# A change to a kernel

A Trainium2 kernel in raw Bass. Each change is traced through the code before it is run; then its result is given, and at the end why.

## The inputs

From the reference program:

~~~python
kernel_name = 'mk_flamingo_gated_d4_seqx_r8_41e615'
~~~

The reference program's inputs, by name, type and shape:

~~~text
x: float32 [4, 256, 256]
ctx_1024: float32 [4, 256, 128]
fside_BxSx2_0: float32 [4, 256, 2]
fside_BxS2xS2_0: float32 [4, 256, 256]
g_xattn: float32 [4]
g_ffn: float32 [4]
L0_xattn_in_proj_w: float32 [256, 128]
L0_xattn_conv_w: float32 [256, 4]
L0_xattn_conv_b: float32 [256]
L0_xattn_x_proj_w: float32 [40, 256]
L0_xattn_dt_proj_w: float32 [256, 8]
L0_xattn_dt_proj_b: float32 [256]
L0_xattn_A_log: float32 [256, 16]
L0_xattn_D: float32 [256]
L0_ffn_A: float32 [8, 64, 256]
L0_ffn_B: float32 [8, 256, 64]
L0_ffn_Wr: float32 [8, 256]
L0_ffn_br: float32 [8]
L1_xattn_Wq: float32 [256, 2048]
L1_xattn_Wk: float32 [128, 2048]
L1_xattn_Wv: float32 [128, 2048]
L1_xattn_Wo: float32 [2048, 256]
L1_xattn_gq: float32 [128]
L1_xattn_gk: float32 [128]
L1_ffn_w_gate: float32 [1024, 256]
L1_ffn_w_up: float32 [1024, 256]
L1_ffn_w_down: float32 [256, 1024]
L2_xattn_Wq: float32 [256, 256]
L2_xattn_Wkv: float32 [128, 512]
L2_xattn_Wout: float32 [256, 256]
L2_xattn_bout: float32 [256]
L2_ffn_gate_w: float32 [8, 256]
L2_ffn_w_up: float32 [8, 1024, 256]
L2_ffn_w_down: float32 [8, 256, 512]
L3_ffn_gate_w: float32 [256, 768]
L3_ffn_up_w: float32 [256, 768]
L3_ffn_down_w: float32 [768, 256]
L3_ffn_gate_scale: float32 [768]
L3_ffn_up_scale: float32 [768]
L3_ffn_down_scale: float32 [256]
~~~

## The kernel

This version passes the check below. Parts that the changes do not touch are left out, as marked.

~~~python
from contextlib import ExitStack
import numpy as np
import concourse.bass as bass
from concourse import mybir
ALU = mybir.AluOpType
ACT = mybir.ActivationFunctionType
AX = mybir.AxisListType
F32 = mybir.dt.float32
BF16 = mybir.dt.bfloat16
F16 = mybir.dt.float16
P = 128
NB, SEQ, DM = 4, 256, 256
NT = NB * SEQ // P
NTOK = NB * SEQ
DC = DM // P
CTX = 128
HALF = 512
# ... lines 18 to 29 left out
class Core:
    def __init__(self, nc, ctx, dram):
        self.nc, self.dram = nc, dram
        sb = lambda name, shape, dt=F32: ctx.enter_context(nc.sbuf_tensor(name, shape, dt))
        self.X = sb("X", [P, NT, DM])
        self.xn = sb("xn", [P, NT, DM])
        self.xnT = sb("xnT", [P, DC, NTOK])
        self.stats = sb("stats", [P, NT, 6])
        self.meanvar = sb("meanvar", [P, NT, 2])
        self.rstd = sb("rstd", [P, NT])
# ... lines 40 to 44 left out
        self.bank = ctx.enter_context(nc.psum_tensor("bank", [P, 8, HALF], F32))
        self.past = []
        self.xn_rows, self.x_rows = (nc.dram_tensor(n, [NTOK + P, DM], F32).ap() for n in ("moe_xn_rows", "moe_x_rows"))
        self.dump_zero = nc.alloc_semaphore(name="dump_zero")
        self.blank = sb("blank", [P, DM])
    def hold_ternary(self, ctx):
        sb = lambda name, shape, dt=F32: ctx.enter_context(self.nc.sbuf_tensor(name, shape, dt))
# ... lines 52 to 54 left out
        sb = lambda name, shape, dt=F32: ctx.enter_context(self.nc.sbuf_tensor(name, shape, dt))
# ... lines 56 to 65 left out
        sb = lambda name, shape, dt=F32: ctx.enter_context(self.nc.sbuf_tensor(name, shape, dt))
        self.wup, self.wdn = sb("wup", [P, 8, DC * 2 * HALF]), sb("wdn", [P, 8, HALF // P * DM])
    def hold_rounded(self, ctx):
        sb = lambda name, shape, dt=F32: ctx.enter_context(self.nc.sbuf_tensor(name, shape, dt))
# ... lines 70 to 77 left out
class Stage:
    def __init__(self, core, name):
        self.core, self.nc, self.name = core, core.nc, name
# ... lines 81 to 95 left out
    def sb(self, name, shape, dt=F32):
        return self.stack.enter_context(self.nc.sbuf_tensor(f"{self.name}_{name}", shape, dt))
# ... lines 98 to 100 left out
    def look_ahead(self):
        self.ahead_stats, self.ahead_aggr, self.ahead_root = (self.sem(n) for n in ("ahead_stats", "ahead_aggr", "ahead_root"))
    def ahead_stats_of(self, dve, tiles):
        c = self.core
        for t in tiles:
            dve.bn_stats(c.stats[:, t, :], c.X[:, t, :]).then_inc(self.ahead_stats, 1)
    def ahead_aggr_of(self, dve, tiles):
        c = self.core
        for t in tiles:
            dve.wait_ge(self.ahead_stats, t + 1)
            dve.bn_aggr(c.meanvar[:, t, :], c.stats[:, t, :]).then_inc(self.ahead_aggr, 1)
    def ahead_roots(self, act):
        c = self.core
        for h in range(2):
            cols = slice(h * NT // 2, (h + 1) * NT // 2)
            act.wait_ge(self.ahead_aggr, (h + 1) * NT // 2)
            act.activation(c.rstd[:, cols], c.meanvar[:, cols, 1], ACT.Sqrt, bias=c.eps[:, 0:1]).then_inc(self.ahead_root, 1)
    def ahead_reciprocal(self, dve, h):
        cols = slice(h * NT // 2, (h + 1) * NT // 2)
        dve.wait_ge(self.ahead_root, h + 1)
        dve.reciprocal(self.core.rstd[:, cols], self.core.rstd[:, cols])
    def normalise_vector(self, dve):
        c = self.core
        for t in range(NT):
            dve.tensor_scalar(c.xn[:, t, :], c.X[:, t, :], c.meanvar[:, t, 0:1], c.rstd[:, t:t + 1],
                              ALU.subtract, ALU.mult).then_inc(self.xn_ready, 1)
    def norm_vector(self, dve, complete=None):
# ... lines 128 to 137 left out
        for h, tiles in enumerate(halves):
# ... lines 139 to 142 left out
            for t in tiles:
                dve.tensor_scalar(c.xn[:, t, :], c.X[:, t, :], c.meanvar[:, t, 0:1], c.rstd[:, t:t + 1],
                                  ALU.subtract, ALU.mult).then_inc(self.xn_ready, 1)
# ... lines 146 to 153 left out
    def norm_root_half(self, act, h):
# ... lines 155 to 157 left out
        act.activation(c.rstd[:, cols], c.meanvar[:, cols, 1], ACT.Sqrt, bias=c.eps[:, 0:1]).then_inc(self.root_done, 1)
# ... lines 159 to 161 left out
    def norm_bring(self, act):
        c = self.core
        for h in range(2):
            act.wait_ge(self.turned, 4 * (h + 1))
            for k in range(DC):
                act.copy(c.xnT[:, k, h * HALF:(h + 1) * HALF], c.bank[:, 2 * k + h, :]).then_inc(self.xnT_ready, 1)
    def norm_scalar(self, act):
        self.norm_root(act)
        self.norm_bring(act)
# ... lines 171 to 179 left out
def stage_ssm(core):
    nc, d = core.nc, core.dram
    NS, TAPS, DR = 16, 4, 8
    CC = 2
    XR = 2 * NS + DR
# ... lines 185 to 193 stand in the diff
        starts = np.cumsum((0,) + widths).tolist()
        conv_w, conv_b, dt_b, skip, a_log, w_x = (chan[:, :, a:a + w] for a, w in zip(starts, widths))
        raw_gates = s.sb("raw_gates", [P, 8])
        a_neg = s.sb("a_neg", [P, CC, NS])
        w_dt2, w_xT = s.sb("w_dt2", [DR, CC * P]), s.sb("w_xT", [DR, CC * P])
# ... lines 199 to 205 stand in the diff
        b_row = s.sb("b_row", [P, NROW, NTOK])
        drive = s.sb("drive", [P, NDRIVE, NTOK])
        state = s.sb("state", [P, 2, CC, NTOK])
        seen = s.sb("seen", [P, NSEEN, HALF])
        small, is_small = s.sb("small", [P, CC, NTOK]), s.sb("is_small", [P, CC, NTOK])
        series = conv
        z_turned = s.sb("z_turned", [P, NT // 2, HALF])
        gated = s.sb("gated", [P, NT // 2, HALF])
        b_spill = nc.dram_tensor("ssm_b_spill", [NS, NTOK], F32).ap()
# ... lines 215 to 224 stand in the diff
        gate = core.gates[:, 0:1]
# ... lines 226 to 238 stand in the diff
            @block.sync
            def _(sp):
                sp.dma_start(w_in[:, :], d["l0x_in"]).then_inc(S["in_s"], 16)
                sp.dma_start(ctxT[:, :], d["ctxT"]).then_inc(S["in_s"], 16)
# ... lines 243 to 250 left out
                for rows in (core.xn_rows, core.x_rows):
                    sp.dma_start(rows[NTOK:NTOK + P, :], core.blank[:, :]).then_inc(core.dump_zero, 16)
                sp.wait_ge(S["rows_ready"], 1)
                sp.dma_start(b_spill, x_rows[0:NS, :]).then_inc(S["b_spilled"], 16)
# ... lines 255 to 268 stand in the diff
                                         ctxT[:, h * HALF:(h + 1) * HALF], start=True, stop=True)
                    last.then_inc(S["in_done"], 1)
                def steps_in(o, k):
                    for h in range(2):
                        last = pe.matmul(bank[:, DT_BANK[o] + h, :], w_c[:, k, o * P:(o + 1) * P],
                                         u[:, k, h * HALF:(h + 1) * HALF], start=k == 0, stop=k == CC - 1,
                                         skip_group_check=True)
                    if k == CC - 1:
                        last.then_inc(S["dt_done"], 1)
                pe.wait_ge(S["blank_set"], 1)
                keep_busy(5)
                pe.wait_ge(S["in_s"], 2 * 16)
                for k in range(CC):
# ... lines 282 to 299 left out
                for h in range(2):
                    for k in range(CC):
                        last = pe.matmul(bank[0:2 * NS, 2 + h, :], w_x[:, k, 0:2 * NS], u[:, k, h * HALF:(h + 1) * HALF],
                                         start=k == 0, stop=k == CC - 1, skip_group_check=True)
                last.then_inc(S["rows_done"], 1)
                pe.wait_ge(S["diag_ready"], CC)
                def skip_term(r):
                    for t in (2 * r, 2 * r + 1):
                        for k in range(CC):
                            at = t % 2 * DM + k * P
                            pe.matmul(bank[:, 4 + r, at:at + P], u[:, k, t * P:(t + 1) * P], skip_diag[:, k, :],
                                      start=t % 2 == 0 and k == 0, stop=False, skip_group_check=True)
                skip_term(0)
                skip_term(1)
                pe.wait_ge(S["rows_ready"], 1)
                for t in range(NT):
# ... lines 316 to 337 stand in the diff
                    last.then_inc(S["turned_round"], 1)
# ... lines 339 to 350 stand in the diff
                    act.wait_ge(S["in_done"], k + 1)
                    act.activation(two(conv[:, k, :]), bank[:, 2 * k:2 * k + 2, :], ACT.Identity,
                                   scale=conv_w[:, k, TAPS - 1:TAPS]).then_inc(S["tapped"], 1)
                def input_of(k):
                    act.wait_ge(S["conv_done"], k + 1)
                    act.activation(u[:, k, :], conv[:, k, :], ACT.Silu, bias=conv_b[:, k, :]).then_inc(S["u_ready"], 1)
                act.preload_act_table_set("silu_and_others")
                act.wait_ge(S["w_s"], 2 * 16)
                for k in range(CC):
                    tap(k)
                act.wait_ge(S["x_turned"], 1)
                act.copy(w_xT[:, :], bank[0:DR, 4, 0:CC * P]).then_inc(S["w_xT_ready"], 1)
                act.wait_ge(S["chained"], 1)
                act.copy(w_c[:, :, :], bank[:, 5, :].rearrange("p (k n) -> p k n", k=CC)).then_inc(S["w_c_ready"], 1)
                input_of(0)
# ... lines 366 to 403 stand in the diff
                    if n == 0:
                        act.wait_ge(S["delta_ready"], k + 1)
                    if i >= 2:
                        act.wait_ge(S["scanned"], i - 1)
                    act.activation(batches(bank[:, h, :])[:, :, 1:SEQ], batches(delta[:, k, h * HALF:(h + 1) * HALF])[:, :, 1:SEQ],
                                   ACT.Exp, scale=a_neg[:, k, n:n + 1]).then_inc(S["decay_ready"], 1)
                def weigh(n, r):
                    act.wait_ge(S["turned_round"], place[n, r] + 1)
                    await_count(act, S["gathered"], 4 * n + r - NSEEN + 1)
                    if (n, r) == (0, 0):
                        act.wait_ge(S["c_ready"], 1)
                    for j in range(2):
                        last = act.activation(seen[:, (4 * n + r) % NSEEN, j * DM:(j + 1) * DM],
# ... lines 417 to 443 stand in the diff
                pool.wait_ge(S["w_s"], 2 * 16)
                pool.wait_ge(S["ident_s"], 16)
# ... lines 446 to 474 stand in the diff
                def chain(ins):
                    steps[0] += 1
                    ins.then_inc(S["step"], 1)
# ... lines 478 to 484 stand in the diff
                    raw = bank[:, 2 * k:2 * k + 2, :].rearrange("p h (b n) -> p (h b) n", b=2)
                    for back in range(1, TAPS):
                        j = TAPS - 1 - back
                        late = out[:, :, back:SEQ]
                        ins = dve.scalar_tensor_tensor(late, raw[:, :, 0:SEQ - back], conv_w[:, k, j:j + 1], late, ALU.mult, ALU.add)
# ... lines 490 to 494 left out
                    dve.bn_stats(core.stats[:, t, :], core.X[:, t, :]).then_inc(s.stats_done, 1)
                for t in range(NT):
                    dve.wait_ge(s.stats_done, t + 1)
# ... lines 498 to 530 stand in the diff
                    dve.tensor_tensor_scan(state[:, n % 2, k, half], bank[:, h, :], drive[:, m % NDRIVE, half], 0.0,
                                           ALU.mult, ALU.add).then_inc(S["scanned"], 1)
                def weigh(n, r):
                    dve.wait_ge(S["turned_round"], place[n, r] + 1)
                    await_count(dve, S["gathered"], 4 * n + r - NSEEN + 1)
                    if n == 0:
                        dve.wait_ge(S["c_ready"], 1)
                    dve.tensor_tensor(two(seen[:, (4 * n + r) % NSEEN, :]), two(bank[:, ring((n, r)), :]),
                                      c_cols[:, n, 2 * r:2 * r + 2].unsqueeze(2).to_broadcast([P, 2, DM]), ALU.mult
                                      ).then_inc(S["dve_emptied"], 1)
# ... lines 541 to 556 stand in the diff
    chain(dve.tensor_tensor(rank, rank, rank8, ALU.mult))
    chain(dve.tensor_reduce(top, rank, AX.X, ALU.max))
    chain(dve.tensor_tensor(hot, rank, wide(top), ALU.is_equal))
def stage_lora_moe(core):
    nc, d = core.nc, core.dram
    NE, RANK = 8, 64
    ER = NE * RANK
    JC = ER // P
    with core.stage("lora") as s:
        wA, wB, wR = s.sb("wA", [P, DC, ER]), s.sb("wB", [P, JC, DM]), s.sb("wR", [P, DC, 32])
        bias, rank8 = s.sb("bias", [P, NE]), s.sb("rank8", [P, NE])
        lg, e8, rank, hot = (s.sb(n, [P, NT, NE]) for n in ("lg", "e8", "rank", "hot"))
        m1, emax, top, total, coef = (s.sb(n, [P, NT]) for n in ("m1", "emax", "top", "total", "coef"))
# ... lines 570 to 572 left out
        NW = DC * BIT_FF
        raw = [s.sb("raw0", [P, NW]), s.sb("raw1", [P, NW]), core.raw_in]
# ... lines 575 to 579 left out
        sums, sums_out = s.sem("sums"), s.sem("sums_out")
        loaded, padded, l_summed, l_brought, logits, shifted, exps, chained = (s.sem(n) for n in (
            "loaded", "padded", "l_summed", "l_brought", "logits", "shifted", "exps", "chained"))
        core.vo_in = s.sem("vo_in")
# ... lines 584 to 588 left out
        bank = core.bank
        lgp = bank[:, 4, 0:2 * P].rearrange("p (h j r) -> p j h r", h=2, j=4)[:, :, :, 0:NE]
        gate = core.gates[:, 4:5]
        with nc.Block() as block:
# ... lines 593 to 612 left out
            def _(pe):
# ... lines 614 to 628 left out
                def turn(t):
                    pe.wait_ge(masked, t + 1)
                    if t >= 2:
                        pe.wait_ge(hT_ready, t - 1)
                    for j in range(JC):
                        last = pe.transpose(bank[:, 2 + t % 2, j * P:(j + 1) * P], hm[:, t % 2, j * P:(j + 1) * P],
                                            core.ident[:, :])
                    last.then_inc(h_turned, 1)
# ... lines 637 to 649 left out
                for t in range(NT):
# ... lines 651 to 658 left out
                    if t == 3:
                        pe.wait_ge(sums, 3)
# ... lines 661 to 663 left out
            def _(act):
                junk = core.wvo[:, :, :].rearrange("p h n -> p (h n)")
                wk_flat, ctxT_flat = core.wk_half[:, 0, :, :].rearrange("p h n -> p (h n)"), core.ctxT_half[:, 0, :]
                def weigh(src, kind, k):
                    cols = slice(k * NTOK, (k + 1) * NTOK)
                    act.wait_ge(sizes_clear, 1)
                    await_count(act, weighed, (0, 2, 3)[kind] + k)
                    act.activation(junk[:, cols], src[:, cols], ACT.Square, scale=2.0 ** -20,
                                   accum_out=sizes[:, 4 * kind + k:4 * kind + k + 1]).then_inc(weighed, 1)
# ... lines 673 to 679 stand in the diff
                act.activation(e8[:, :, :], lg[:, :, :], ACT.Exp).then_inc(exps, 1)
                for t in range(NT):
                    act.wait_ge(h_turned, t + 1)
                    if t >= 2:
                        act.wait_ge(out_done, t - 1)
                    act.copy(hmT[:, t % 2, :, :], bank[:, 2 + t % 2, :]).then_inc(hT_ready, 1)
                    if t == 1:
                        act.wait_ge(half_in[0], 16)
                        weigh(core.wk_in, 0, 0)
                    if t == 2:
                        weigh(core.wk_in, 0, 1)
# ... lines 691 to 700 left out
                    if t == 6:
                        act.wait_ge(sized, 1)
                        act.activation(core.half_power[:, :], size[:, :], ACT.Sqrt, scale=2.0 ** 40).then_inc(rooted, 1)
# ... lines 704 to 713 left out
            @block.vector
            def _(dve):
                links = [0]
                def chain(ins):
# ... lines 718 to 724 stand in the diff
                dve.wait_ge(logits, 1)
                chain(dve.tensor_tensor(lg[:, :, :].rearrange("p (j h) e -> p j h e", h=2), lgp,
                                        bias[:, :].unsqueeze(1).unsqueeze(1).to_broadcast([P, NT // 2, 2, NE]), ALU.add))
                chain(dve.tensor_reduce(m1[:, :], lg[:, :, :], AX.X, ALU.max))
                dve.tensor_tensor(lg[:, :, :], lg[:, :, :], wide(m1[:, :]), ALU.subtract).then_inc(shifted, 1)
# ... lines 730 to 732 left out
                one_hot_max(dve, s, chain, e8[:, :, :], emax[:, :], mid(rank8[:, :]), rank[:, :, :], top[:, :], hot[:, :, :])
# ... lines 734 to 740 left out
                def half_scales():
                    power, scale = core.half_power[:, :], core.half_scale[:, :]
# ... lines 743 to 746 left out
                    dve.tensor_scalar(scale, scale, HALF_TOP, None, ALU.mult).then_inc(half_ready, 1)
# ... lines 748 to 785 left out
def stage_attention_16(core):
    nc, d = core.nc, core.dram
    NH, HD = 16, 128
# ... lines 789 to 792 left out
    with core.stage("a16") as s:
# ... lines 794 to 809 left out
        bias = s.sb("bias", [P, 2, 2])
# ... lines 811 to 821 left out
        S = {n: s.sem(n) for n in names}
        bank = core.bank
        gate = core.gates[:, 1:2]
# ... lines 825 to 835 left out
        with nc.Block() as block:
# ... lines 837 to 850 left out
            def _(pe):
# ... lines 852 to 956 left out
                def turn(n, j):
                    i = 2 * n + j
                    pe.wait_ge(S["p_ready"], i + 1)
                    await_count(pe, S["pT_ready"], i)
                    for kc in range(2):
                        for q in range(2):
                            last = pe.transpose(bank[:, 4, kc * SEQ + q * P:kc * SEQ + (q + 1) * P],
                                                prob[:, j, q, kc * P:(kc + 1) * P], core.ident[:, :])
                    last.then_inc(S["p_turned"], 1)
# ... lines 966 to 975 left out
                def out(n, m, j):
# ... lines 977 to 982 left out
                    for q in range(2):
                        for a, b in THREE:
                            last = pe.matmul(bank[:, j, q * DM:(q + 1) * DM], mix_half[:, a, j, q * P:(q + 1) * P],
                                             vo_half[b][:, bass.ds(n - NH * m, 1), :].rearrange("p h n -> p (h n)"),
                                             start=first and q == 0 and (a, b) == THREE[0], stop=final and (a, b) == THREE[-1],
                                             skip_group_check=True)
                    last.then_inc(S["out_done"], 1)
                def keep_busy(n):
                    for _ in range(n):
                        pe.matmul(bank[:, 0, :], wk[:, 0, 0, :], ctxT[:, 0, 0:HALF], start=True, stop=True)
# ... lines 993 to 1043 left out
            def _(act):
# ... lines 1045 to 1115 left out
                def exps(n, p, j):
# ... lines 1117 to 1121 left out
                    for q in range(2):
                        last = act.activation(prob[:, j, q, :], bank[:, 2 + j, q * SEQ:(q + 1) * SEQ], ACT.Exp,
                                              scale=q_factor[:, p, 2 * j + q:2 * j + q + 1],
                                              bias=bias[:, j, q:q + 1], accum_out=total[:, j, q:q + 1])
# ... lines 1126 to 1213 left out
            def _(dve):
# ... lines 1215 to 1293 left out
                def top(n, j):
                    i = 2 * n + j
                    dve.wait_ge(S["s_done"], i + 1)
                    await_count(dve, S["exp_done"], i - 1)
                    dve.tensor_reduce(bias[:, j, :], bank[:, 2 + j, :].rearrange("p (q n) -> p q n", q=2), AX.X, ALU.max,
                                      negate=True).then_inc(S["top"], 1)
# ... lines 1300 to 1386 left out
def stage_bitnet(core):
# ... lines 1388 to 1392 left out
    NW = DC * FF
    with core.stage("bit") as s:
# ... lines 1395 to 1411 left out
        consts, step = s.sem("consts"), s.sem("step")
# ... lines 1413 to 1420 left out
        bank = core.bank
        gate = core.gates[:, 5:6]
        half_bf = lambda b: bank[:, b, :].bitcast(BF16)
        XQ_BANK = (5, 7)
        with nc.Block() as block:
# ... lines 1426 to 1430 left out
            def _(pe):
# ... lines 1432 to 1448 left out
                def turn(n):
                    pe.wait_ge(inter_ready, n + 1)
                    if n >= 1:
                        pe.wait_ge(interT_ready, n)
                    for j in range(4):
                        last = pe.transpose(bank[:, 2, j * P:(j + 1) * P], inter[:, n % 2, j * P:(j + 1) * P],
                                            core.ident[:, :])
                    last.then_inc(inter_turned, 1)
# ... lines 1457 to 1568 left out
            def _(dve):
                steps = [0]
                def chain(ins):
                    steps[0] += 1
                    ins.then_inc(step, 1)
                    dve.wait_ge(step, steps[0])
# ... lines 1575 to 1611 left out
                def butterflies(t):
                    dve.wait_ge(h_done, 2 * t + 2)
                    f0, f1 = fly[:, 0, :], fly[:, 1, :]
                    pair = lambda a, m: a.rearrange("p (a two b) -> p a two b", two=2, b=m * P)
# ... lines 1616 to 1642 left out
def stage_attention_32(core):
    nc, d = core.nc, core.dram
    NH, HD = 32, 8
# ... lines 1646 to 1654 left out
    SHIFT_ONE = 2.0 ** 13
    VW = HD + 1
    QUAD = 4
# ... lines 1658 to 1663 left out
    with core.stage("a32") as s:
# ... lines 1665 to 1692 left out
        S = {n: s.sem(n) for n in names}
        placed = [s.sem(f"placed{k}") for k in range(NSH)]
        bank = core.bank
        half = lambda j: bank[:, j, :].bitcast(F16)
        gate = core.gates[:, 2:3]
# ... lines 1698 to 1752 left out
                def keep_busy(n, into):
                    for _ in range(n):
                        pe.matmul(bank[:, into, :], k_stack[:, 0, 0:P], k_stack[:, 0, 0:HALF], start=True, stop=True)
# ... lines 1756 to 2000 left out
                def chain(ins):
                    steps[0] += 1
                    ins.then_inc(S["step"], 1)
                    dve.wait_ge(S["step"], steps[0])
# ... lines 2005 to 2030 left out
                dve.tensor_scalar(w_scale[:, :], w_scale[:, :], TOP, None, ALU.mult).then_inc(S["step"], 1)
                dve.tensor_scalar(power[:, :], power[:, :], 1.0 / TOP, None, ALU.mult).then_inc(S["step"], 1)
# ... lines 2033 to 2119 left out
def stage_moe(core):
    nc, d = core.nc, core.dram
    NE, FF = 8, 512
    JC = FF // P
# ... lines 2124 to 2132 left out
        lg, e8, rest, rank, hot, hot2, place = (s.sb(n, [P, NT, NE]) for n in (
            "lg", "e8", "rest", "rank", "hot", "hot2", "place"))
        m1, emax, esec, top, total = (s.sb(n, [P, NT]) for n in ("m1", "emax", "esec", "top", "total"))
        share = s.sb("share", [P, 2, NT])
        chosen = s.sb("chosen", [P, NT, NE], BF16)
        before, ones_h = s.sb("before", [P, P], BF16), s.sb("ones_h", [P, P], BF16)
# ... lines 2139 to 2165 left out
        xn_rows, x_rows = core.xn_rows, core.x_rows
# ... lines 2167 to 2172 left out
        core.x_back = [s.sem(f"x_back{h}") for h in range(2)]
        x_in = [s.sem(f"x_in{k}") for k in range(XBUF)]
        x_turned, xT_ready, up_done, silu_done, mixed, a_turned, aT_ready, down_done, y_ready = (s.sem(n) for n in (
            "x_turned", "xT_ready", "up_done", "silu_done", "mixed", "a_turned", "aT_ready", "down_done", "y_ready"))
        bank = core.bank
# ... lines 2178 to 2181 left out
        gate = core.gates[:, 6:7]
# ... lines 2183 to 2289 left out
                def keep_busy(n):
                    for _ in range(n):
                        pe.matmul(bank[:, 4, :], core.ident[:, :], core.xnT[:, 0, 0:HALF], start=True, stop=True)
# ... lines 2293 to 2404 left out
                def chain(ins):
                    links[0] += 1
                    ins.then_inc(chained, 1)
                    dve.wait_ge(chained, links[0])
# ... lines 2409 to 2520 left out
def stage_smooth_quant(core):
# ... lines 2522 to 2524 left out
    with core.stage("sq") as s:
# ... lines 2526 to 2548 left out
        w_in, c_in, step, shift_ready = s.sem("w_in"), s.sem("c_in"), s.sem("step"), s.sem("shift_ready")
        both = lambda n: [s.sem(f"{n}{r}") for r in range(2)]
        ratio, root, diag_s, row_s, diag_w, row_w, rowcopy_w = (both(n) for n in (
            "ratio", "root", "diag_s", "row_s", "diag_w", "row_w", "rowcopy_w"))
# ... lines 2553 to 2555 left out
        silu_done, a_ready, a_turned, times, added = (s.sem(n) for n in (
            "silu_done", "a_ready", "a_turned", "times", "added"))
        bank = core.bank
        gate = core.gates[:, 3:4]
# ... lines 2560 to 2566 left out
        with nc.Block() as block:
# ... lines 2568 to 2573 left out
            def _(pe):
                def keep_busy(n):
                    for _ in range(n):
                        pe.matmul(bank[:, 7, 0:2 * P], core.ones[:, :], core.ones[:, :].unsqueeze(1).to_broadcast([P, 2, P]),
                                  start=True, stop=True)
# ... lines 2579 to 2603 left out
                def quantised(r):
                    C = CHUNKS[r]
# ... lines 2606 to 2675 left out
            def _(dve):
                steps = [0]
                def chain(ins):
                    steps[0] += 1
                    ins.then_inc(step, 1)
                    dve.wait_ge(step, steps[0])
# ... lines 2682 to 2694 left out
                def quantised(r):
                    C = CHUNKS[r]
# ... lines 2697 to 2763 left out
def stage_fp8_ffn(core):
    nc, d = core.nc, core.dram
    FF = 768
    JC = FF // P
# ... lines 2768 to 2778 left out
        bank = core.bank
        split = lambda i, a: a[:, :].rearrange("p (c f) -> p c f", c=(DC, DC, JC)[i])
        w3 = [split(i, w) for i, w in enumerate(core.rounded_w)]
        gate = core.gates[:, 7:8]
# ... lines 2783 to 2879 left out
        core = Core(nc, ctx, dram)
# ... lines 2881 to 2970 left out
~~~

## The check

Each version is built for the chip and then run in the instruction-level simulator with its race detector on. The run must end, and the outputs must be finite and agree with the reference within bounds. A version can fail by a data race, a semaphore race, a deadlock, NaN or inf, wrong values, a read of memory that it has not written, or a refusal by the build. The simulator fills memory that was never written with NaN and refuses most reads of bytes that still belong to an earlier tile. The race detector takes semaphore waits and drains, with what follows from them, as order. Queue order serves between TensorE's matmuls and transposes, except in the row-tile case below; on another engine it does not order a compute instruction's write after an earlier compute instruction's read, whatever the distance. It also counts as data races, when nothing orders them, two engines on one PSUM bank and 32-partition quadrant, reads included; two matmuls from different row tiles of one tiling mode into one bank and quadrant; and two Pool instructions in which different Q7 cores both read or both write the same 16 partitions, the cores being counted from each operand's start partition. A wait on an engine's compute instruction covers its earlier compute instructions. Most reads of SBUF or PSUM bytes last written under another tensor's name are refused, padding included.

## Change 1, to the kernel above

~~~diff
--- before.py
+++ after.py
@@ -185,9 +185,11 @@
     NROW, NDRIVE, NSEEN = 4, 4, 4
     STEPS = CC * NS
     ROUNDS = NT // 2
-    Z_STEP = 8
+    BY_POOL = 5
+    LOG16 = 2.7725887
     LOG1P = (-0.22763299, 0.33254349, -0.49999199, 1.0)
     with core.stage("ssm") as s:
+        s.look_ahead()
         w_in, ctxT = s.sb("w_in", [P, CC * P]), s.sb("ctxT", [P, NTOK])
         widths = (TAPS, 1, 1, 1, NS, XR)
         chan = s.sb("chan", [P, CC, sum(widths)])
@@ -199,7 +201,7 @@
         w_c = s.sb("w_c", [P, CC, CC * P])
         skip_diag = s.sb("skip_diag", [P, CC, P])
         c_cols = s.sb("c_cols", [P, NS, NT])
-        sixteenth, log_var = s.sb("sixteenth", [P, 1]), s.sb("log_var", [P, NT])
+        mask_bias, log_var = s.sb("mask_bias", [P, CC, 1]), s.sb("log_var", [P, NT])
         conv = s.sb("conv", [P, CC, NTOK])
         u, delta, du, positive = (s.sb(n, [P, CC, NTOK]) for n in ("u", "delta", "du", "positive"))
         x_rows = s.sb("x_rows", [2 * NS, NTOK])
@@ -215,10 +217,10 @@
         names = ("in_s", "w_s", "ident_s", "x_s", "gates_s", "set_up", "blank_set",
                  "in_done", "tapped", "conv_done", "u_ready", "x_turned", "w_xT_ready", "chained", "w_c_ready",
                  "rows_done", "rows_ready", "c_turned", "c_ready",
-                 "dt_done", "abs_done", "e_ready", "positive_ready", "small_known", "delta_ready", "soft", "a_exp",
-                 "a_ready", "step", "banks_zero", "diag_ready", "b_spilled", "logged", "root", "z_normal",
-                 "du_ready", "first_drive", "decay_ready", "drive_ready", "scanned", "turned_round", "act_emptied",
-                 "dve_emptied", "gathered", "gates_ready", "silu_z_done", "y_ready")
+                 "dt_done", "abs_done", "e_ready", "positive_ready", "small_known", "topped", "delta_ready", "soft", "a_exp",
+                 "a_ready", "step", "banks_zero", "diag_ready", "limits_ready", "b_spilled", "logged", "root", "z_normal",
+                 "first_du", "second_du", "decay_ready", "drive_ready", "scanned", "turned_round", "act_emptied",
+                 "dve_emptied", "gathered", "gates_ready", "silu_z_done", "y_direct", "y_ready", "x_added", "x_closed")
         S = {n: s.sem(n) for n in names}
         b_in = [s.sem(f"b_in{r}") for r in range(NROW)]
         bank = core.bank
@@ -226,13 +228,13 @@
         DT_BANK = (0, 6)
         two = lambda a: a.rearrange("p (h n) -> p h n", h=2)
         batches = lambda a: a.rearrange("p (b n) -> p b n", n=SEQ)
-        rounds = []
-        for n in range(NS):
-            rounds += [(n, r) for r in range(ROUNDS)] + [(n, "z")] * (Z_STEP <= n < Z_STEP + ROUNDS)
+        LAST = NS - 1
+        rounds = [("z", r) for r in range(ROUNDS)] + [(n, r) for n in range(NS) for r in range(ROUNDS)]
         place = {q: i for i, q in enumerate(rounds)}
-        by_vector = lambda q: q[1] == 3 or q == (NS - 1, 2)
-        emptied = {q: sum(by_vector(o) == by_vector(q) for o in rounds[:place[q] + 1]) for q in rounds}
-        ring = lambda q: 2 + place[q] % 2
+        direct = ((LAST, 0), (LAST, 1))
+        by_vector = lambda q: q[0] != "z" and q[1] == 3 and q[0] < LAST - 1
+        emptied = {q: sum(by_vector(o) == by_vector(q) for o in rounds[:place[q] + 1]) for q in rounds if q not in direct}
+        ring = lambda q: {(LAST, 2): 0, (LAST, 3): 1}.get(q, 3 - place[q] % 2)
         def await_emptied(engine, q):
             engine.wait_ge(S["dve_emptied" if by_vector(q) else "act_emptied"], emptied[q])
         with nc.Block() as block:
@@ -255,14 +257,13 @@
                 sp.wait_ge(S["b_spilled"], 16)
                 for n in range(NS):
                     if n >= NROW:
-                        sp.wait_ge(S["first_drive"], 1)
-                        sp.wait_ge(S["drive_ready"], CC * (n - NROW + 1) - 1)
+                        sp.wait_ge(S["drive_ready"], CC * (n - NROW + 1))
                     sp.dma_start(b_row[:, n % NROW, :], b_spill[n, :].partition_broadcast(P)).then_inc(b_in[n % NROW], 16)
             @block.tensor
             def _(pe):
-                def keep_busy(n):
+                def keep_busy(n, at=7):
                     for _ in range(n):
-                        pe.matmul(bank[:, 7, 0:DM], core.blank[:, 0:P], core.blank[:, :], start=True, stop=True)
+                        pe.matmul(bank[:, at, 0:DM], core.blank[:, 0:P], core.blank[:, :], start=True, stop=True)
                 def in_proj(k):
                     for h in range(2):
                         last = pe.matmul(bank[:, 2 * k + h, :], w_in[:, k * P:(k + 1) * P],
@@ -316,22 +317,18 @@
                     last = pe.transpose(bank[:, 2, t * 2 * NS:(t + 1) * 2 * NS], x_rows[:, t * P:(t + 1) * P],
                                         core.ident[0:2 * NS, 0:2 * NS])
                 last.then_inc(S["c_turned"], 1)
-                pe.wait_ge(S["positive_ready"], CC)
-                skip_term(2)
-                skip_term(3)
-                pe.wait_ge(S["c_ready"], 1)
                 def turn(q):
                     n, r = q
-                    if place[q] >= 2:
+                    if place[q] >= 2 and ring(q) >= 2:
                         await_emptied(pe, rounds[place[q] - 2])
-                    if r == "z":
+                    if n == "z":
                         pe.wait_ge(S["z_normal"], NT)
                     else:
                         pe.wait_ge(S["scanned"], 4 * n + 3 + r // 2)
                     for j in range(2):
                         for k in range(CC):
-                            if r == "z":
-                                src = core.xn[:, 2 * (n - Z_STEP) + k, j * P:(j + 1) * P]
+                            if n == "z":
+                                src = core.xn[:, 2 * r + k, j * P:(j + 1) * P]
                             else:
                                 src = state[:, n % 2, k, (2 * r + j) * P:(2 * r + j + 1) * P]
                             last = pe.transpose(bank[:, ring(q), j * DM + k * P:j * DM + (k + 1) * P], src, core.ident[:, :])
@@ -339,12 +336,25 @@
                 def gather(n, r):
                     await_emptied(pe, (n, r))
                     pe.matmul(bank[:, 4 + r, :], core.ident[:, :], seen[:, (4 * n + r) % NSEEN, :],
-                              start=False, stop=n == NS - 1, skip_group_check=True).then_inc(S["gathered"], 1)
-                for q, before in zip(rounds, [None] + rounds[:-1]):
+                              start=False, stop=n >= LAST - 1, skip_group_check=True).then_inc(S["gathered"], 1)
+                turn(("z", 0))
+                pe.wait_ge(S["positive_ready"], CC)
+                pe.wait_ge(S["small_known"], CC)
+                skip_term(2)
+                skip_term(3)
+                pe.wait_ge(S["c_ready"], 1)
+                for r in range(1, ROUNDS):
+                    turn(("z", r))
+                await_emptied(pe, ("z", 2))
+                keep_busy(8, ring((0, 0)))
+                for q, previous in zip(rounds[ROUNDS:-2], [None] + rounds[ROUNDS:-3]):
                     turn(q)
-                    if before is not None and before[1] != "z":
-                        gather(*before)
-                gather(*rounds[-1])
+                    if previous is not None and previous not in direct:
+                        gather(*previous)
+                turn((LAST, 2))
+                turn((LAST, 3))
+                gather(LAST, 2)
+                gather(LAST, 3)
             @block.scalar
             def _(act):
                 def tap(k):
@@ -366,38 +376,30 @@
                 input_of(1)
                 act.preload_act_table_set("natural_log_exp_and_others")
                 act.activation(a_neg[:, :, :], a_log[:, :, :], ACT.Exp).then_inc(S["a_exp"], 1)
-                def exponential(k):
-                    act.wait_ge(S["dt_done"], k + 1)
-                    act.activation(two(delta[:, k, :]), bank[:, DT_BANK[k]:DT_BANK[k] + 2, :], ACT.Abs, bias=dt_b[:, k, :]
-                                   ).then_inc(S["abs_done"], 1)
-                    act.wait_ge(S["abs_done"], k + 1)
-                    act.activation(small[:, k, :], delta[:, k, :], ACT.Exp, scale=-1.0).then_inc(S["e_ready"], 1)
-                def logarithm(k):
-                    act.wait_ge(S["e_ready"], k + 1)
-                    act.activation(delta[:, k, :], small[:, k, :], ACT.Ln, bias=1.0).then_inc(S["soft"], 1)
-                    act.activation(is_small[:, k, :], small[:, k, :], ACT.Relu, scale=-1.0, bias=sixteenth[:, 0:1]
-                                   ).then_inc(S["small_known"], 1)
-                def positive_part(k):
-                    act.activation(two(positive[:, k, :]), bank[:, DT_BANK[k]:DT_BANK[k] + 2, :], ACT.Relu,
-                                   bias=dt_b[:, k, :]).then_inc(S["positive_ready"], 1)
-                act.wait_ge(S["set_up"], 3)
-                for k in range(CC):
-                    exponential(k)
-                logarithm(0)
-                act.wait_ge(S["rows_done"], 1)
-                act.copy(two(x_rows[:, :]), bank[0:2 * NS, 2:4, :]).then_inc(S["rows_ready"], 1)
-                positive_part(0)
-                logarithm(1)
-                positive_part(1)
+                act.wait_ge(S["set_up"], 2)
                 act.wait_ge(s.aggr_done, NT)
                 act.activation(log_var[:, :], core.meanvar[:, :, 1], ACT.Ln, bias=core.eps[:, 0:1]).then_inc(S["logged"], 1)
                 act.wait_ge(S["logged"], 1)
                 act.activation(core.rstd[:, :], log_var[:, :], ACT.Exp, scale=-0.5).then_inc(S["root"], 1)
+                def soft_parts(k):
+                    raw = bank[:, DT_BANK[k]:DT_BANK[k] + 2, :]
+                    act.wait_ge(S["dt_done"], k + 1)
+                    act.activation(two(delta[:, k, :]), raw, ACT.Abs, bias=dt_b[:, k, :]).then_inc(S["abs_done"], 1)
+                    act.wait_ge(S["abs_done"], k + 1)
+                    act.activation(small[:, k, :], delta[:, k, :], ACT.Exp, scale=-1.0).then_inc(S["e_ready"], 1)
+                    act.wait_ge(S["e_ready"], k + 1)
+                    act.activation(delta[:, k, :], small[:, k, :], ACT.Ln, bias=1.0).then_inc(S["soft"], 1)
+                    act.activation(two(positive[:, k, :]), raw, ACT.Relu, bias=dt_b[:, k, :]).then_inc(S["positive_ready"], 1)
+                    act.wait_ge(S["limits_ready"], 1)
+                    act.activation(two(is_small[:, k, :]), raw, ACT.Relu, scale=-1.0, bias=mask_bias[:, k, :]
+                                   ).then_inc(S["small_known"], 1)
+                soft_parts(0)
+                act.wait_ge(S["rows_done"], 1)
+                act.copy(two(x_rows[:, :]), bank[0:2 * NS, 2:4, :]).then_inc(S["rows_ready"], 1)
+                soft_parts(1)
                 act.wait_ge(S["c_turned"], 1)
                 act.copy(c_cols[:, :, :], bank[:, 2, 0:NT * 2 * NS].rearrange("p (t n) -> p n t", t=NT)[:, NS:2 * NS, :]
                          ).then_inc(S["c_ready"], 1)
-                act.wait_ge(S["a_ready"], 1)
-                act.wait_ge(S["banks_zero"], 1)
                 def decay(i):
                     m, h = i // 2, i % 2
                     n, k = m // CC, m % CC
@@ -417,27 +419,30 @@
                                               bank[:, ring((n, r)), j * DM:(j + 1) * DM], ACT.Copy,
                                               scale=c_cols[:, n, 2 * r + j:2 * r + j + 1])
                     last.then_inc(S["act_emptied"], 1)
-                def bring_z(n):
-                    act.wait_ge(S["turned_round"], place[n, "z"] + 1)
-                    act.copy(z_turned[:, n - Z_STEP, :], bank[:, ring((n, "z")), :]).then_inc(S["act_emptied"], 1)
                 decay(0)
+                decay(1)
+                for r in range(ROUNDS):
+                    act.wait_ge(S["turned_round"], place["z", r] + 1)
+                    act.copy(z_turned[:, r, :], bank[:, ring(("z", r)), :]).then_inc(S["act_emptied"], 1)
                 for n in range(NS):
                     for r in range(3):
-                        decay(4 * n + r + 1)
+                        if 4 * n + r >= 1:
+                            decay(4 * n + r + 1)
                         if n >= 1:
                             weigh(n - 1, r)
-                    if n + 1 < NS:
+                    if n < LAST:
                         decay(4 * n + 4)
-                    if n >= 1 and (n - 1, "z") in place:
-                        bring_z(n - 1)
-                for r in range(2):
-                    weigh(NS - 1, r)
+                weigh(LAST - 1, 3)
                 act.preload_act_table_set("silu_and_others")
                 act.wait_ge(S["gates_s"], 3 * 16)
                 act.activation(core.gates[:, :], raw_gates[:, :], ACT.Tanh).then_inc(S["gates_ready"], 1)
-                act.wait_ge(S["act_emptied"], emptied[NS - 1, 1])
-                for r in range(ROUNDS):
-                    act.activation(z_turned[:, r, :], z_turned[:, r, :], ACT.Silu).then_inc(S["silu_z_done"], 1)
+                for half in range(2):
+                    weigh(LAST, 2 + half)
+                    for r in (2 * half, 2 * half + 1):
+                        act.wait_ge(S["act_emptied"], emptied["z", r])
+                        act.activation(z_turned[:, r, :], z_turned[:, r, :], ACT.Silu).then_inc(S["silu_z_done"], 1)
+                act.preload_act_table_set("sqrt_and_others")
+                s.ahead_roots(act)
             @block.gpsimd
             def _(pool):
                 pool.memset(core.blank[:, :], 0.0).then_inc(S["blank_set"], 1)
@@ -446,29 +451,35 @@
                 for k in range(CC):
                     pool.tensor_scalar(skip_diag[:, k, :], core.ident[:, :], skip[:, k, :], None, ALU.mult
                                        ).then_inc(S["diag_ready"], 1)
-                pool.wait_ge(S["du_ready"], 1)
+                pool.tensor_scalar(mask_bias[:, :, :], dt_b, -1.0, -LOG16, ALU.mult, ALU.add).then_inc(S["limits_ready"], 1)
+                pool.wait_ge(S["root"], 1)
+                for t in range(BY_POOL, NT):
+                    pool.tensor_scalar(core.xn[:, t, :], core.X[:, t, :], core.meanvar[:, t, 0:1], core.rstd[:, t:t + 1],
+                                       ALU.subtract, ALU.mult).then_inc(S["z_normal"], 1)
+                def top(k):
+                    pool.wait_ge(S["soft"], k + 1)
+                    pool.wait_ge(S["positive_ready"], k + 1)
+                    pool.tensor_tensor(delta[:, k, :], positive[:, k, :], delta[:, k, :], ALU.add).then_inc(S["topped"], 1)
+                top(0)
+                pool.wait_ge(S["delta_ready"], 1)
+                pool.tensor_tensor(du[:, 0, :], delta[:, 0, :], u[:, 0, :], ALU.mult).then_inc(S["first_du"], 1)
+                top(1)
                 def drives(m):
                     n, k = m // CC, m % CC
-                    if k == 0 or m == 1:
+                    if k == 0:
                         pool.wait_ge(b_in[n % NROW], 16 * (n // NROW + 1))
+                    if m < CC:
+                        pool.wait_ge(S[("first_du", "second_du")[m]], 1)
                     if m >= NDRIVE:
                         pool.wait_ge(S["scanned"], 2 * (m - NDRIVE) + 2)
                     pool.tensor_tensor(drive[:, m % NDRIVE, :], du[:, k, :], b_row[:, n % NROW, :], ALU.mult
                                        ).then_inc(S["drive_ready"], 1)
-                def normal(t):
-                    pool.wait_ge(S["root"], 1)
-                    pool.tensor_scalar(core.xn[:, t, :], core.X[:, t, :], core.meanvar[:, t, 0:1], core.rstd[:, t:t + 1],
-                                       ALU.subtract, ALU.mult).then_inc(S["z_normal"], 1)
-                for m in range(1, STEPS):
-                    if m == CC:
-                        pool.wait_ge(S["first_drive"], 1)
+                for m in range(STEPS):
                     drives(m)
-                    if CC * (Z_STEP - 5) <= m < CC * (Z_STEP - 5) + NT:
-                        normal(m - CC * (Z_STEP - 5))
-                for r in range(ROUNDS):
+                for r in range(2):
                     pool.wait_ge(S["y_ready"], r + 1)
                     pair = core.X[:, 2 * r:2 * r + 2, :].rearrange("p t n -> p (t n)")
-                    pool.tensor_tensor(pair, pair, gated[:, r, :], ALU.add)
+                    pool.tensor_tensor(pair, pair, gated[:, r, :], ALU.add).then_inc(S["x_added"], 1)
             @block.vector
             def _(dve):
                 steps = [0]
@@ -478,7 +489,6 @@
                     dve.wait_ge(S["step"], steps[0])
                 dve.memset(core.ones[:, :], 1.0).then_inc(S["set_up"], 1)
                 dve.memset(core.eps[:, :], LN_EPS).then_inc(S["set_up"], 1)
-                dve.memset(sixteenth[:, :], 1.0 / 16).then_inc(S["set_up"], 1)
                 for k in range(CC):
                     dve.wait_ge(S["tapped"], k + 1)
                     out = conv[:, k, :].rearrange("p (b n) -> p b n", b=NB)
@@ -498,33 +508,29 @@
                     dve.bn_aggr(core.meanvar[:, t, :], core.stats[:, t, :]).then_inc(s.aggr_done, 1)
                 dve.wait_ge(S["a_exp"], 1)
                 dve.tensor_scalar(a_neg[:, :, :], a_neg[:, :, :], -1.0, None, ALU.mult).then_inc(S["a_ready"], 1)
+                dve.wait_ge(S["root"], 1)
+                for t in range(BY_POOL):
+                    dve.tensor_scalar(core.xn[:, t, :], core.X[:, t, :], core.meanvar[:, t, 0:1], core.rstd[:, t:t + 1],
+                                      ALU.subtract, ALU.mult).then_inc(S["z_normal"], 1)
                 for k in range(CC):
                     dve.wait_ge(S["e_ready"], k + 1)
                     chain(dve.tensor_scalar(series[:, k, :], small[:, k, :], LOG1P[0], None, ALU.mult))
                     for c in LOG1P[1:]:
                         chain(dve.scalar_tensor_tensor(series[:, k, :], series[:, k, :], c, small[:, k, :], ALU.add, ALU.mult))
                     dve.wait_ge(S["small_known"], k + 1)
-                    dve.wait_ge(S["soft"], k + 1)
-                    chain(dve.copy_predicated(delta[:, k, :], is_small[:, k, :].bitcast(mybir.dt.uint32), series[:, k, :]))
-                    dve.wait_ge(S["positive_ready"], k + 1)
-                    dve.tensor_tensor(delta[:, k, :], positive[:, k, :], delta[:, k, :], ALU.add).then_inc(S["delta_ready"], 1)
+                    dve.wait_ge(S["topped"], k + 1)
+                    dve.copy_predicated(delta[:, k, :], is_small[:, k, :].bitcast(mybir.dt.uint32), series[:, k, :]
+                                        ).then_inc(S["delta_ready"], 1)
                     if k == 0:
                         dve.memset(bank[:, 0:2, 0:HALF].rearrange("p h (b n) -> p h b n", n=SEQ)[:, :, :, 0:1], 0.0
                                    ).then_inc(S["banks_zero"], 1)
-                dve.wait_ge(S["delta_ready"], 1)
-                chain(dve.tensor_tensor(du[:, 0, :], delta[:, 0, :], u[:, 0, :], ALU.mult))
-                dve.wait_ge(b_in[0], 16)
-                dve.tensor_tensor(drive[:, 0, :], du[:, 0, :], b_row[:, 0, :], ALU.mult).then_inc(S["first_drive"], 1)
                 dve.wait_ge(S["delta_ready"], CC)
-                dve.tensor_tensor(du[:, 1, :], delta[:, 1, :], u[:, 1, :], ALU.mult).then_inc(S["du_ready"], 1)
+                dve.tensor_tensor(du[:, 1, :], delta[:, 1, :], u[:, 1, :], ALU.mult).then_inc(S["second_du"], 1)
                 def scan(i):
                     m, h = i // 2, i % 2
                     n, k = m // CC, m % CC
                     half = slice(h * HALF, (h + 1) * HALF)
-                    if m == 0:
-                        dve.wait_ge(S["first_drive"], 1)
-                    else:
-                        dve.wait_ge(S["drive_ready"], m)
+                    dve.wait_ge(S["drive_ready"], m + 1)
                     if n >= 2:
                         dve.wait_ge(S["turned_round"], place[n - 2, 2 * h + 1] + 1)
                     dve.wait_ge(S["decay_ready"], i + 1)
@@ -541,16 +547,43 @@
                 for n in range(NS):
                     for i in range(4 * n, 4 * n + 4):
                         scan(i)
-                    if n >= 1:
+                    if 1 <= n < LAST:
                         weigh(n - 1, 3)
-                weigh(NS - 1, 2)
-                weigh(NS - 1, 3)
+                def last_state(r):
+                    dve.wait_ge(S["turned_round"], place[LAST, r] + 1)
+                    dve.wait_ge(S["gathered"], ROUNDS * (LAST - 1) + r + 1)
+                    for j in range(2):
+                        part = slice(j * DM, (j + 1) * DM)
+                        last = dve.scalar_tensor_tensor(gated[:, r, part], bank[:, ring((LAST, r)), part],
+                                                        c_cols[:, LAST, 2 * r + j:2 * r + j + 1], bank[:, 4 + r, part],
+                                                        ALU.mult, ALU.add)
+                    last.then_inc(S["y_direct"], 1)
+                def close(r):
+                    dve.wait_ge(S["silu_z_done"], r + 1)
+                    if r < 2:
+                        dve.wait_ge(S["y_direct"], r + 1)
+                        y = gated[:, r, :]
+                    else:
+                        dve.wait_ge(S["gathered"], ROUNDS * LAST + r - 1)
+                        y = bank[:, 4 + r, :]
+                    dve.scalar_tensor_tensor(gated[:, r, :], y, gate, z_turned[:, r, :], ALU.mult, ALU.mult
+                                             ).then_inc(S["y_ready"], 1)
+                for r in range(2):
+                    last_state(r)
                 dve.wait_ge(S["gates_ready"], 1)
                 for r in range(ROUNDS):
-                    dve.wait_ge(S["silu_z_done"], r + 1)
-                    dve.wait_ge(S["gathered"], 4 * (NS - 1) + r + 1)
-                    dve.scalar_tensor_tensor(gated[:, r, :], bank[:, 4 + r, :], gate, z_turned[:, r, :], ALU.mult, ALU.mult
-                                             ).then_inc(S["y_ready"], 1)
+                    close(r)
+                for r in range(2, ROUNDS):
+                    dve.wait_ge(S["y_ready"], r + 1)
+                    pair = core.X[:, 2 * r:2 * r + 2, :].rearrange("p t n -> p (t n)")
+                    dve.tensor_tensor(pair, pair, gated[:, r, :], ALU.add).then_inc(S["x_closed"], 1)
+                for r in range(ROUNDS):
+                    dve.wait_ge(S["x_added"], r + 1) if r < 2 else dve.wait_ge(S["x_closed"], r - 1)
+                    s.ahead_stats_of(dve, range(2 * r, 2 * r + 2))
+                    if r % 2:
+                        s.ahead_aggr_of(dve, range(2 * r - 2, 2 * r + 2))
+                for h in range(2):
+                    s.ahead_reciprocal(dve, h)
 def one_hot_max(dve, s, chain, e, m, rank8, rank, top, hot):
     wide = lambda a: a.unsqueeze(2).to_broadcast([P, NT, 8])
     chain(dve.tensor_tensor(rank, e, wide(m), ALU.is_equal))
@@ -673,7 +706,7 @@
                 def high(halves, src, kind, k):
                     cols = slice(k * NTOK, (k + 1) * NTOK)
                     act.activation(halves[:, cols], src[:, cols], ACT.Copy, scale=core.half_scale[:, kind:kind + 1])
-                s.norm_scalar(act)
+                s.norm_bring(act)
                 act.wait_ge(l_summed, 1)
                 act.copy(l_rows[:, :], bank[:, 7, 0:SEQ]).then_inc(l_brought, 1)
                 act.wait_ge(shifted, 1)
@@ -718,7 +751,7 @@
                     links[0] += 1
                     ins.then_inc(chained, 1)
                     dve.wait_ge(chained, links[0])
-                s.norm_vector(dve)
+                s.normalise_vector(dve)
                 wide = lambda a: a.unsqueeze(2).to_broadcast([P, NT, NE])
                 mid = lambda a: a.unsqueeze(1).to_broadcast([P, NT, NE])
                 dve.wait_ge(loaded, 5 * 16)
~~~

### Trace

1. The hunks, in diff order.
 - Constants: `Z_STEP` goes; `BY_POOL`, `LOG16` and `s.look_ahead()` (three semaphores) arrive.
 - `sixteenth` becomes `mask_bias` [P,2,1].
 - Semaphores: `topped`, `limits_ready`, `first_du`, `second_du`, `y_direct`, `x_added` and `x_closed` are added; `du_ready` and `first_drive` go.
 - Rounds: the z rounds move to the front; `direct`, `by_vector`, `emptied` and `ring` are redefined (banks 3, 2, and 0, 1 at the end).
 - SP: `b_row` reuse waits `drive_ready` only.
 - PE: z turns first, `keep_busy` into bank 3, the last state gathered for r = 2, 3 only.
 - ACT: softplus reordered, `rstd` earlier, and the waits on `a_ready` and `banks_zero` dropped; z copies, late silu and roots.
 - Pool: `mask_bias`, three xn tiles, `top`, `du` 0, all drives, two X adds.
 - DVE: five xn tiles, the `du` 1 product, `last_state`, `close`, two X adds, stats ahead.
 - Lora: `norm_bring` and `normalise_vector`.

2. Ring and places. z0..z3 take places 0..3 and banks 3,2,3,2; (0,0) is place 4, bank 3; (15,0) is place 64, bank 3; (15,1) is 65, bank 2; (15,2) and (15,3) take banks 0 and 1. Does z0 overwrite something live? Bank 3 last held the `rows_done` product, read by the `x_rows` copy; PE has waited `rows_ready`. z1 writes bank 2, read by the `c_cols` copy; `pe.wait_ge(S["c_ready"], 1)` stands before it.

3. `keep_busy(8, ring((0, 0)))` writes bank 3 after `await_emptied(pe, ("z", 2))`, which is `act_emptied` >= 3. ACT's third increment is the z2 copy out of bank 3. Queue order then serves for turn (0,0), so bank 3 is safe here.

4. Emptied counts. Vector rounds are (0..13, 3), and DVE weighs `n-1` for n = 1..14, giving 14 rounds. ACT does four z, then (0..14, 0..2), then (14,3), then (15,2), (15,3): the order of `rounds` without `direct`. Turn (15,1) awaits rounds[63] = (14,3), not a direct one, so there is no KeyError. Gathers number 60 before (15,2); `close(2)` waits 4*15+2-1 = 61 and `close(3)` 62. The counts agree.

5. Banks 0 and 1 at the end: turn (15,2) waits `scanned` >= 60+3+1 = 64, all scans, so DVE has finished reading banks 0 and 1, and with it ACT's decays.

6. The removed ACT waits. Gone are `act.wait_ge(S["a_ready"], 1)` and `act.wait_ge(S["banks_zero"], 1)`. What orders the first decay now? Its own line is `act.wait_ge(S["delta_ready"], k + 1)`; for i = 0 that is m = 0, k = 0, so `delta_ready` >= 1. `a_neg`'s negation is an earlier DVE instruction than that increment, so `a_ready` is covered.

7. `banks_zero` is different. On DVE, k = 0: `dve.copy_predicated(...).then_inc(S["delta_ready"], 1)`, and only then `dve.memset(bank[:, 0:2, 0:HALF]...[:, :, :, 0:1], 0.0).then_inc(S["banks_zero"], 1)`. The memset follows the increment that decay(0) waits for. decay(0) writes bank 0, columns 1..255 of each batch, all 128 partitions; decay(1) writes bank 1, also with `delta_ready` >= 1. The memset writes column 0 of the same two banks. Addresses are disjoint, but bank and quadrant are the same.

8. Does any other path carry the memset to ACT before decay(0)? From `soft_parts(0)` on, ACT waits before it: `dt_done`, `abs_done`, `e_ready` (its own), `limits_ready` (Pool, set early), `rows_done`, `c_turned`. PE from `rows_done` to `c_turned` waits `diag_ready` and `rows_ready`. Unprinted PE lines before `rows_done` cannot wait `banks_zero`: in the earlier version `positive_part(0)`, which the memset needed, came after ACT's own wait on `rows_done`, and that would have been a cycle. ACT's `root` is earlier still. Nothing DVE does after the memset reaches ACT before decay(0). The pair is unordered, though ACT's softplus for k = 1 would usually leave time for the memset. The Trainium skill's PSUM page states that two engines on one bank and quadrant collide even at disjoint columns, writes included.

9. Does the scan see the zero column? DVE waits `delta_ready` >= 2 before `du` 1; that increment comes from a DVE instruction after the memset, so the scan's read is covered. The fault lies between ACT and DVE alone.

10. `last_state` takes `bank[:, ring((LAST, r)), part]` and `bank[:, 4 + r, part]` as the two tensor inputs of one `scalar_tensor_tensor`, both in PSUM. The Trainium skill's PSUM page allows VectorE one PSUM tensor input; a second reads as zeros with no error. If the build has a check, it refuses first; if not, the values of tokens 0..511 are wrong on a chip, and whether the simulator shows it is not stated. This is a second fault, met later in the run than step 7.

11. Softplus: `mask_bias` = -dt_b - ln 16, so `is_small` is positive only where the raw value plus bias is below -ln 16; there `positive` is 0 and the series replaces the sum. Pool's `top` waits `soft` and `positive_ready`; `copy_predicated` waits `topped` and `small_known`. The memset reads nothing, and ACT's three reads of banks 0 and 1 end at `small_known`, which DVE awaited.

12. `du` and drives: `first_du` is waited by Pool itself for m = 0, `second_du` for m = 1; scan waits `drive_ready` >= m+1. `z_normal` reaches 8 from DVE 5 plus Pool 3, and PE waits only the total. Nothing cyclic appears: `root` comes before `soft_parts` on ACT, and DVE waits `root` before the series.

13. The tail: Pool adds X tiles 0..3 after `y_ready`, later than DVE's xn reads; DVE adds tiles 4..7, Pool's earlier reads of 5..7 being covered by `drive_ready`. Stats wait `x_added` r+1 or `x_closed` r-1 = 1, 2. Roots wait `ahead_aggr` 4 and 8. Consistent.

14. Forecast: the missing order between the DVE memset and ACT's decays in banks 0 and 1 holds on the graph whatever the timing, and it is met in the first scan step. The double PSUM input is the rival, as a refusal or as wrong values. A data race is the likeliest first failure.

Verdict before the run: it fails with a data race (chance of passing: 8 in 100).

### Result

The version was refused by the build.

~~~text
AssertionError: scalar_tensor_tensor: in0 and in1 cannot both be in PSUM; an instruction reads at most one non-scalar input from PSUM (copy one to SBUF first)
  line 2914, in build: stage_ssm(core)
  line 483, in stage_ssm: @block.vector
  line 572, in _: last_state(r)
  line 557, in last_state: last = dve.scalar_tensor_tensor(gated[:, r, part], bank[:, ring((LAST, r)), part],
~~~

## Trying a fix

Step 10 found it: line 557, reached from `last_state(r)`, passes the ring bank as in0 and `bank[:, 4 + r, part]` as in1, both PSUM. The running sum is first copied into `gated`. Step 7's unordered memset is mended with a wait on `banks_zero`.

~~~diff
--- before.py
+++ after.py
@@ -420,4 +420,5 @@
                                               scale=c_cols[:, n, 2 * r + j:2 * r + j + 1])
                     last.then_inc(S["act_emptied"], 1)
+                act.wait_ge(S["banks_zero"], 1)
                 decay(0)
                 decay(1)
@@ -553,8 +554,9 @@
                     dve.wait_ge(S["turned_round"], place[LAST, r] + 1)
                     dve.wait_ge(S["gathered"], ROUNDS * (LAST - 1) + r + 1)
+                    chain(dve.tensor_copy(gated[:, r, :], bank[:, 4 + r, :]))
                     for j in range(2):
                         part = slice(j * DM, (j + 1) * DM)
                         last = dve.scalar_tensor_tensor(gated[:, r, part], bank[:, ring((LAST, r)), part],
-                                                        c_cols[:, LAST, 2 * r + j:2 * r + j + 1], bank[:, 4 + r, part],
+                                                        c_cols[:, LAST, 2 * r + j:2 * r + j + 1], gated[:, r, part],
                                                         ALU.mult, ALU.add)
                     last.then_inc(S["y_direct"], 1)
~~~

Each product now reads one PSUM input, and `chain` orders the copy before both halves read and overwrite `gated` in place. The memset needs only ACT's `soft_parts(0)` and Pool's `top(0)`, so the restored wait closes no cycle. No space is added. The remaining risk is a fault that the refusal hid, in left-out waits on `set_up` or in the handover of `xn` and `rstd` to the lora stage. Chance of passing: 77 in 100.

The patched version deadlocked.

~~~text
DeadlockException: Deadlock detected!
simulate(): machine quiescent with 16 timeline(s) still parked — deadlock:
  The program has branches, so an instruction said to be still to come may never run.
  Core 0: PE is stuck at I-700 (Matmult, kernel.py:338): ssm_act_emptied (Sem154) is 52 and must be >= 53. Everything found on this core that adds to it has run; ACT I-1083 (Activation, kernel.py:418) is the last in program order.
  Core 0: PL is stuck at I-1636 (EventSemaphore, just before kernel.py:746): barrier_Pool_Activation_PE_DVE_SP_gather (Sem96) is 1 and must be >= 4. SP I-2003 (Drain, just before kernel.py:877) would add 1, but comes 17 instructions after I-1634, where SP is stuck; 34 more instructions would add to it.
[cut]
~~~

### A second try, on top of the first

The run shows that the refusal is gone and a deadlock it hid now shows; the first patch touched none of these counts. PE holds at the matmul of `gather(LAST, 2)`, which needs `act_emptied` at 53. ACT adds 4 for the z copies, 45 for n = 0..14 with r = 0..2, 1 for (14,3) and 2 for (15,2) and (15,3): 52, the message's total. The change's `emptied` drops the `direct` rounds as keys, but its sum still counts (15,0) and (15,1), which no `weigh` empties. So (15,2) is given 49+1+2+1 = 53 instead of 51, and (15,3) 54 instead of 52. Step 4 missed this. Pool's barrier wait follows from PE. The sum must skip `direct`; adding increments elsewhere would announce copies that do not exist.

~~~diff
--- before.py
+++ after.py
@@ -234,5 +234,6 @@
         direct = ((LAST, 0), (LAST, 1))
         by_vector = lambda q: q[0] != "z" and q[1] == 3 and q[0] < LAST - 1
-        emptied = {q: sum(by_vector(o) == by_vector(q) for o in rounds[:place[q] + 1]) for q in rounds if q not in direct}
+        emptied = {q: sum(by_vector(o) == by_vector(q) for o in rounds[:place[q] + 1] if o not in direct)
+                   for q in rounds if q not in direct}
         ring = lambda q: {(LAST, 2): 0, (LAST, 3): 1}.get(q, 3 - place[q] % 2)
         def await_emptied(engine, q):
~~~

Only the counts of (15,2) and (15,3) change, to 51 and 52, the exact increments of their own `weigh` calls; the z counts and `dve_emptied` stay. `gathered` then reaches 62, which `close(3)` awaits. The last turns await no later emptied count, so no cycle forms. The tail and the handover to the lora stage have not been seen to finish, and a race or wrong values there remain possible. Chance of passing: 82 in 100.

The patched version passed the check.

The run confirms the patched version against the check; it was not run on a chip. The copy into `gated` and the corrected sum cure both faults. The `banks_zero` wait supplies missing order, but no run tested it alone, so it is not proven. Given up: the direct add from PSUM. The memset could instead stand before `copy_predicated`.

## Why change 1 failed

Two rules decide the case. An instruction may read one non-scalar input from PSUM; the build's message says it, and the Trainium skill's PSUM page gives the same limit for VectorE. The scalar from `c_cols` does not count. Before the change the accumulators met only `z_turned`, in SBUF, so no instruction took two PSUM tensors.

The second rule is that a wait's threshold must not be above the increments that the code makes. The `direct` rounds are turned, but `last_state` empties them and increments `y_direct`, neither of the emptied semaphores. A prefix sum over `rounds` therefore has to skip them. Before the change every round was copied out by a counted instruction and every entry of `rounds` stood for one increment, which kept the same sum true.

On a chip. The build refuses this version, so no program exists and nothing reaches a chip.

The trace in hindsight. Step 10 found the operands and the limit, but left the outcome at "If the build has a check, it refuses first". Step 14 then ranked a data race above it. Step 10's "met later in the run" is false: an operand's memory is fixed when the instruction is built, so a refusal precedes every run. The printed `close` shows the legal form.

Step 4's "The counts agree" is false too. It listed the order in which ACT empties the rounds as `rounds` "without `direct`", but the sum in `emptied` ran over `rounds` with them. The deadlock showed it once the refusal was gone. Its counts of 14 rounds weighed by DVE and 60 gathers before (15,2) hold, as do the 64 scans of step 5.

Steps 7 and 8, the missing order between the memset and the first decays, trace correctly on the printed lines; no run shows that race. The patched version does not have it, since `act.wait_ge(S["banks_zero"], 1)` stands before `decay(0)`.

To carry over. When a change fuses a PSUM accumulator into a VectorE instruction that already reads a PSUM tile, count the non-scalar inputs in PSUM. Two of them are refused when the kernel is built, so that fault ranks ahead of any race in the run. When the change also takes rounds out of a counted hand-over, recount every threshold that is summed over the rounds: leaving them out of the keys does not leave them out of the sum.
